# A change to a kernel

A Trainium2 kernel in raw Bass. Each change is traced through the code before it is run; then its result is given, and at the end why.

## The inputs

From the reference program:

~~~python
kernel_name = 'mk_conv_seq_d1_conv_nchw128_1b53e5'
~~~

The reference program's inputs, by name, type and shape:

~~~text
x: float32 [16, 128, 64, 64]
L0_conv_fc1_w: float32 [256, 128]
L0_conv_fc1_b: float32 [256]
L0_conv_dw_w: float32 [256, 1, 3, 3]
L0_conv_dw_b: float32 [256]
L0_conv_in_proj_w: float32 [512, 256]
L0_conv_in_proj_b: float32 [512]
L0_conv_x_proj_w: float32 [2, 48, 256]
L0_conv_dt_proj_w: float32 [2, 256, 16]
L0_conv_dt_proj_b: float32 [2, 256]
L0_conv_A_log: float32 [2, 256, 16]
L0_conv_Ds: float32 [2, 256]
L0_conv_out_norm_w: float32 [256]
L0_conv_out_norm_b: float32 [256]
L0_conv_out_proj_w: float32 [256, 256]
L0_conv_out_proj_b: float32 [256]
L0_conv_norm_w: float32 [256]
L0_conv_norm_b: float32 [256]
L0_conv_fc2_w: float32 [128, 256]
L0_conv_fc2_b: float32 [128]
~~~

## The kernel

This version passes the check below. Parts that the changes do not touch are left out, as marked.

~~~python
from contextlib import ExitStack
import numpy as np
import concourse.bass as bass
from concourse import mybir
ALU = mybir.AluOpType
ACT = mybir.ActivationFunctionType
F32 = mybir.dt.float32
BF16 = mybir.dt.bfloat16
IMAGES, DIM, H, W = 16, 128, 64, 64
P = 128
INNER, STATES, RANK, DIRS = 256, 16, 16, 2
HALVES = INNER // P
TOKENS = H * W
WIN = 512
WINS = TOKENS // WIN
BLOCKS = WIN // P
HALF = WIN // 2
PRES = TOKENS // HALF
ROWS = HALF // W
STEPS = DIRS * WINS
TAPS = 9
PARTS = 3
SPREAD = PARTS * STATES
C_AT, DT_AT = 64, 96
LOW = DT_AT + RANK
EPS = 1e-6
RING = 4
LAG = 3
C_PAIRS = 4
C_RING = 2 * C_PAIRS
EXP_CAP = 40.0
LN_EXP_SET = "natural_log_exp_and_others"
SILU_SET = "silu_and_others"
class Step:
    def __init__(self, b, k, w, parity, first_image, last_image):
        self.b, self.k, self.w, self.parity = b, k, w, parity
        self.s = b * STEPS + k * WINS + w
        self.static_w = w if isinstance(w, int) else None
        w0 = self.static_w
        self.first = first_image and k == 0 and w0 == 0
        self.last = last_image and k == 1 and w0 == WINS - 1
        self.pre = not last_image
        self.pre_index = (b + 1) * PRES + k * WINS + w
# ... lines 44 to 53 left out
        self.keep_y0 = self.left == 0
        self.keep_window = WINS - 1 if (k == 1 and w0 == 0) else w - 1
# ... lines 56 to 63 left out
            self.post1 = w0 == 0 and not first_image
            self.post2 = w0 in (0, 1) and not first_image
            self.p1 = b * WINS - 1
            self.p1_window = 0
            self.p2 = b * WINS - 2 + w
            self.p2_window = 1 - w if w0 in (0, 1) else 0
        self.post1_before = (k == 1 and (w0 is None or w0 >= 2)) or (k == 0 and w0 in (0, 1) and not first_image)
        self.p1_before = self.p2
def walk(engine, do_step):
    def image(b, first, last):
        for k in range(DIRS):
            head = WINS if first and k == 1 else 2
            for w in range(head):
                do_step(Step(b, k, w, w % 2, first, last))
            if head < WINS:
                with engine.Fori(1, WINS // 2 - 1) as j:
                    for par in range(2):
                        do_step(Step(b, k, 2 * j + par, par, first, last))
                for w in range(WINS - 2, WINS):
                    do_step(Step(b, k, w, w % 2, first, last))
    image(0, True, False)
    with engine.Fori(1, IMAGES - 1) as b:
        image(b, False, False)
    image(IMAGES - 1, False, True)
def blocks_of(window):
    if isinstance(window, int):
        return slice(window * BLOCKS, (window + 1) * BLOCKS)
    return bass.ds(window * BLOCKS, BLOCKS)
def wait(engine, sem, value):
    if isinstance(value, int) and value <= 0:
        return
    engine.wait_ge(sem, value)
def build(nc, d):
    ctx = ExitStack()
    with ctx:
        def sb(name, shape, dt=F32):
            return ctx.enter_context(nc.sbuf_tensor(name, shape, dt))
        def ps(name, shape):
            return ctx.enter_context(nc.psum_tensor(name, shape, F32))
        def sem(name):
            return ctx.enter_context(nc.semaphore(name))
        x_flat = d["x"].rearrange("b c h w -> b c (h w)")
        out_flat = d["out"].rearrange("b c h w -> b c (h w)")
        c_dram = nc.dram_tensor("c_scratch", (2, STATES, WIN), F32, kind="Internal").ap()
        xi_dram = nc.dram_tensor("xi_scratch", (IMAGES, P, HALVES, TOKENS), F32, kind="Internal").ap()
        z_dram = nc.dram_tensor("z_scratch", (IMAGES, P, HALVES, TOKENS), F32, kind="Internal").ap()
# ... lines 110 to 119 left out
        dt_b = sb("dt_b", [P, HALVES])
        A = sb("A", [P, DIRS, HALVES, STATES])
        D = sb("D", [P, DIRS, HALVES])
# ... lines 123 to 144 left out
        dt_lin = sb("dt_lin", [P, HALVES, WIN])
        dt_exp = sb("dt_exp", [P, HALVES, WIN])
# ... lines 147 to 152 left out
        y0 = sb("y0", [P, TOKENS // P, INNER])
        yt = sb("yt", [P, BLOCKS, INNER])
        gated = sb("gated", [P, HALVES, WIN])
        z_in = sb("z_in", [P, HALVES, WIN])
# ... lines 157 to 173 left out
        y_bank = ps("y_bank", [P, BLOCKS, INNER])
        post_bank = ps("post_bank", [P, WIN])
        pre_bank = ps("pre_bank", [P, WIN])
# ... lines 177 to 197 left out
        s_y = sem("y_added")
        s_skip = sem("skip_ready")
        s_skip_y = sem("skip_added")
        s_y0 = sem("y0_saved")
        s_yt = sem("y_total_ready")
        s_low = sem("low_ranks_ready")
        s_high = sem("part_high_ready")
        s_lowr = sem("low_rows_copied")
        s_sub = sem("part_subtracted")
        s_mid = sem("part_mid_ready")
        s_parts = sem("parts_ready")
        s_dtp = sem("dt_projected")
        s_lin = sem("dt_linear_copied")
        s_cap = sem("dt_capped")
        s_e = sem("dt_exp_ready")
        s_ln = sem("dt_log_ready")
        s_dt = sem("dt_ready")
        s_dtx = sem("dtx_ready")
        s_conv = sem("conv_ready")
        s_hid = sem("hidden_ready")
        s_xip = sem("xi_projected")
        s_zp = sem("z_projected")
        s_xia = sem("xi_ready")
        s_za = sem("z_ready")
# ... lines 222 to 228 left out
        s_g = sem("norm1_affine_done")
        s_gz = sem("gated_ready")
        s_op = sem("out_projected")
        s_o = sem("out_projection_copied")
# ... lines 233 to 257 left out
        SETUP_DVE = 9
        block = ctx.enter_context(nc.Block())
        @block.sync
        def _(sp):
            for where, what in constants:
                sp.dma_start(where, what).then_inc(s_const, 16)
            def ahead(*values):
                for v in values:
                    if isinstance(v, bass.AP):
                        sp.lower_ap_dma(v)
                    elif not isinstance(v, int):
                        sp.lower_val(v)
# ... lines 270 to 287 left out
            def store_pre(q, b, hw):
                tok = slice(hw * HALF, (hw + 1) * HALF)
                xi_to, z_to = xi_dram[b, :, :, tok], z_dram[b, :, :, tok]
                ahead(q + 1, xi_to, z_to)
                wait(sp, s_xia, q + 1)
                sp.dma_start(xi_to, xi_out[:, :, :]).then_inc(s_xi_st, 16)
                wait(sp, s_za, q + 1)
                sp.dma_start(z_to, z_out[:, :, :]).then_inc(s_z_st, 16)
            def load_window(s1, b, k, win, par, skips=0):
                src = xi_dram[b, :, :, win * WIN:(win + 1) * WIN]
                stored = 16 * (b * PRES + 2 * win + 2)
                ahead(skips, stored, s1 - 1, 2 * s1, 2 * (s1 - 1), src)
                wait(sp, s_skip, skips)
                wait(sp, s_xi_st, stored)
                wait(sp, s_dtx, 2 * (s1 - 1))
                wait(sp, s_low, s1 - 1)
                wait(sp, s_lin, 2 * s1)
                sp.dma_start(xi[par][:, :, :], src).then_inc(s_xi_in, 16)
                sp.dma_start(low_w[:, :, :], d["low_w"][k].rearrange("(a p) n -> p a n", p=P)).then_inc(s_xi_in, 16)
                sp.dma_start(dt_w[DT_AT:LOW, :], d["dt_w_t"][k]).then_inc(s_xi_in, 16)
                sp.dma_start(dt_b[:, :], d["dt_b"][k]).then_inc(s_xi_in, 16)
            def load_z(p, b, win):
                src = z_dram[b, :, :, win * WIN:(win + 1) * WIN]
                stored = 16 * (b * PRES + 2 * win + 2)
                ahead(p, stored, src)
                wait(sp, s_gz, p)
                wait(sp, s_z_st, stored)
                sp.dma_start(z_in[:, :, :], src).then_inc(s_z_in, 16)
            def load_x(p, b, win):
                src = x_flat[b, :, win * WIN:(win + 1) * WIN]
                ahead(p, src)
                wait(sp, s_res, p)
                sp.dma_start(x_in[:, :], src).then_inc(s_x_in, 16)
            def store_out(p, b, win):
                to = out_flat[b, :, win * WIN:(win + 1) * WIN]
                ahead(p + 1, to)
                wait(sp, s_res, p + 1)
                sp.dma_start(to, result[:, :]).then_inc(s_out_st, 16)
# ... lines 326 to 329 left out
            def image(b, first, last):
                for i in range(STEPS):
                    k, w = divmod(i, WINS)
                    s = b * STEPS + i
                    q = (b + 1) * PRES + i
                    skips = b * WINS + max(0, i - WINS)
                    if i + 1 < STEPS:
                        k1, w1 = divmod(i + 1, WINS)
                        load_window(s + 1, b, k1, w1 if k1 == 0 else WINS - 1 - w1, (i + 1) % 2, skips)
                    elif not last:
                        load_window(s + 1, b + 1, 0, 0, 0, skips)
                    if k == 1 and w >= 1:
                        load_z(b * WINS + w - 1, b, WINS - w)
                    if k == 1 and w >= 2:
                        load_x(b * WINS + w - 2, b, WINS + 1 - w)
                    if not first and i == 0:
                        load_z(b * WINS - 1, b - 1, 0)
                    if not first and i < 2:
                        load_x(b * WINS - 2 + i, b - 1, 1 - i)
                    if not last:
                        load_pre(q, b + 1, i)
                    if i == 0:
                        if not first:
                            store_pre(q - 1, b, PRES - 1)
                    elif not last:
                        store_pre(q - 1, b + 1, i - 1)
                    if k == 1 and w >= 2:
                        store_out(b * WINS + w - 2, b, WINS + 1 - w)
                    if not first and i < 2:
                        store_out(b * WINS - 2 + i, b - 1, 1 - i)
# ... lines 360 to 372 left out
        def _(pe):
            mm = nc.tensor.matmul
            def turn(out, in_, start):
                return mm(out, in_, ident[:, :], is_transpose=True, start=start, stop=True, skip_group_check=True)
# ... lines 377 to 392 left out
            def in_proj(bank, base, a, done):
                out = bank[:, a * HALF:(a + 1) * HALF]
                cols = slice(base + a * P, base + (a + 1) * P)
                for c in range(HALVES):
                    mm(out, in_w[:, c, cols], hidden[:, c, :], start=(c == 0), stop=False)
                last = mm(out, in_b[:, cols], ones[:, :], start=False, stop=True)
                if a == HALVES - 1:
                    last.then_inc(done, 1)
            def low_ranks(s1, par):
                pe.wait_ge(s_xi_in, 64 * (s1 + 1))
                for c in range(HALVES):
                    last = mm(pre_bank[0:LOW, :], low_w[:, c, :], xi[par][:, c, :], start=(c == 0), stop=(c == HALVES - 1))
                last.then_inc(s_low, 1)
            def subtract(s1, i):
                if i == 0:
                    pe.wait_ge(s_lowr, s1 + 1)
                    pe.wait_ge(s_high, s1 + 1)
                else:
                    pe.wait_ge(s_mid, s1 + 1)
                part = part_high if i == 0 else part_mid
                mm(pre_bank[0:LOW, :], minus[:, i, :], part[:, :], start=False, stop=True,
                   skip_group_check=True).then_inc(s_sub, 1)
            def dt_proj(s1, a):
                if a == 0:
                    pe.wait_ge(s_parts, s1 + 1)
                else:
                    pe.wait_ge(s_lin, 2 * s1 + 1)
                mm(pre_bank[:, :], dt_w[DT_AT:LOW, a * P:(a + 1) * P], low_rows[DT_AT:LOW, :],
                   start=True, stop=True).then_inc(s_dtp, 1)
            def spread_b(s, n, par):
                if n == 0:
                    pe.wait_ge(s_parts, s + 1)
                wait(pe, s_u0, s * STATES + n - 1)
                mm(b_bank[n % 2][:, :], select[:, n, :], parts[par][:, :], start=True, stop=True).then_inc(s_b, 1)
            def add_y(s, n, left, st):
                pe.wait_ge(s_hc, s * STATES + n + 1)
                if n == 0:
                    if left == 0:
                        pe.wait_ge(s_y0, st.kept_before + 1)
                    elif left == 1:
                        pe.wait_ge(s_yt, st.p1 + 1)
                for a in range(HALVES):
                    for j in range(BLOCKS):
                        last = turn(y_bank[:, j, a * P:(a + 1) * P], hc[:, n % RING, a, j * P:(j + 1) * P],
                                    start=(n == 0 and a == 0 and j % 2 == 0))
                last.then_inc(s_y, 1)
            def add_skip(count):
                pe.wait_ge(s_skip, count)
                for a in range(HALVES):
                    for j in range(BLOCKS):
                        last = turn(y_bank[:, j, a * P:(a + 1) * P], skip[:, a, j * P:(j + 1) * P], start=False)
                last.then_inc(s_skip_y, 1)
            def turn1(p, a):
                if a == 0:
                    pe.wait_ge(s_norm[0], p + 1)
                else:
                    pe.wait_ge(s_g, 2 * p + 1)
                for j in range(BLOCKS):
                    last = turn(post_bank[:, j * P:(j + 1) * P], yt[:, j, a * P:(a + 1) * P], start=True)
                last.then_inc(s_t1, 1)
            def out_proj(p, a, jj):
                if jj == 0:
                    if a == 0:
                        pe.wait_ge(s_gz, p + 1)
                    else:
                        pe.wait_ge(s_o, 2 * p + 1)
                j = 2 * a + jj
                out = post_bank[:, jj * INNER:(jj + 1) * INNER]
                for c in range(HALVES):
                    mm(out, gated[:, c, j * P:(j + 1) * P], out_w[:, c, :], start=(c == 0), stop=False)
                last = mm(out, ones[:, 0:P], out_b[:, :], start=False, stop=True)
                if jj == 1:
                    last.then_inc(s_op, 1)
            def turn2(p, a):
                if a == 0:
                    pe.wait_ge(s_norm[1], p + 1)
                else:
                    pe.wait_ge(s_ot, 2 * p + 1)
                for j in range(BLOCKS):
                    last = turn(post_bank[:, j * P:(j + 1) * P], o[:, j, a * P:(a + 1) * P], start=True)
                last.then_inc(s_t2, 1)
            def fc2(p):
                pe.wait_ge(s_ot, 2 * p + 2)
                for c in range(HALVES):
                    last = mm(post_bank[:, :], fc2_w[:, c, :], o_t[:, c, :], start=(c == 0), stop=(c == HALVES - 1))
                last.then_inc(s_fc2, 1)
            pe.wait_ge(s_setup_dve, SETUP_DVE)
            pe.wait_ge(s_setup_act, 3)
            def pre_alone(q):
                pe.wait_ge(s_halo, 48 * (q + 1))
                wait(pe, s_xia, q)
                conv(q, 0, HALVES * (TAPS + 1))
                pe.wait_ge(s_hid, q + 1)
                for a in range(HALVES):
                    in_proj(pre_bank, 0, a, s_xip)
                wait(pe, s_za, q)
                for a in range(HALVES):
                    in_proj(post_bank, INNER, a, s_zp)
# ... lines 491 to 493 left out
            pe.wait_ge(s_xia, PRES)
            pe.wait_ge(s_za, PRES)
            low_ranks(0, 0)
            subtract(0, 0)
# ... lines 498 to 501 left out
            def step(st):
                s, par, nxt = st.s, st.parity, 1 - st.parity
                for n in range(STATES):
                    if n + 1 < STATES:
                        spread_b(s, n + 1, par)
                    elif not st.last:
                        spread_b(s + 1, 0, nxt)
                    if n in (2, 3) and st.finish:
                        if n == 2 and st.post1_before:
                            pe.wait_ge(s_o, 2 * st.p1_before + 2)
                        in_proj(post_bank, INNER, n - 2, s_zp)
                    if n >= LAG:
                        add_y(s, n - LAG, st.left, st)
                    elif not st.first:
                        add_y(s - 1, STATES - LAG + n, None, st)
                    if st.k == 1 and n == 5:
                        add_skip(st.b * WINS + st.w + 1)
                    if not st.last:
                        if n == 4:
                            if st.finish:
                                pe.wait_ge(s_xia, st.pre_index)
                            low_ranks(s + 1, nxt)
                        if n in (5, 6):
                            subtract(s + 1, n - 5)
                        if n in (7, 8):
                            dt_proj(s + 1, n - 7)
                    if st.pre:
                        if n == 9:
                            pe.wait_ge(s_halo, 48 * (st.pre_index + 1))
                            pe.wait_ge(s_lin, 2 * (s + 1) + 2)
                        if 9 <= n < 13:
                            conv(st.pre_index, 5 * (n - 9), 5 * (n - 8))
                        if n in (14, 15):
                            if n == 14:
                                pe.wait_ge(s_hid, st.pre_index + 1)
                            in_proj(pre_bank, 0, n - 14, s_xip)
                    if n < 2 and st.post1_before:
                        out_proj(st.p1_before, 1, n)
                    if st.post2:
                        if n == 6:
                            if st.finish:
                                pe.wait_ge(s_za, st.pre_index)
                            turn2(st.p2, 0)
                        if n == 7:
                            turn2(st.p2, 1)
                        if n == 8:
                            fc2(st.p2)
                    if st.post1:
                        if n == 10:
                            if st.post2:
                                pe.wait_ge(s_res, st.p2 + 1)
                            elif st.finish:
                                pe.wait_ge(s_za, st.pre_index)
                            turn1(st.p1, 0)
                        if n == 11:
                            turn1(st.p1, 1)
                        if n in (13, 14):
                            out_proj(st.p1, 0, n - 13)
            walk(pe, step)
            end = IMAGES * WINS
            s_end = IMAGES * STEPS
            for n in range(STATES - LAG, STATES):
                add_y(s_end - 1, n, None, None)
            out_proj(end - 2, 1, 0)
            out_proj(end - 2, 1, 1)
            for p in (end - 2, end - 1):
                if p == end - 1:
                    pe.wait_ge(s_res, p)
                    turn1(p, 0)
                    turn1(p, 1)
                    for a in range(2):
                        out_proj(p, a, 0)
                        out_proj(p, a, 1)
                else:
                    pe.wait_ge(s_o, 2 * p + 2)
                turn2(p, 0)
                turn2(p, 1)
                fc2(p)
        @block.scalar
        def _(act):
            run = nc.scalar.activation
            nc.scalar.preload_act_table_set(LN_EXP_SET)
            act.wait_ge(s_const, 16 * len(constants))
            run(A[:, :, :, :], A[:, :, :, :], ACT.Exp).then_inc(s_setup_act, 1)
            nc.scalar.copy(select[:, :, :], select_f32).then_inc(s_setup_act, 1)
            nc.scalar.copy(minus[:, :, :], minus_f32).then_inc(s_setup_act, 1)
            def silu_hidden(q):
                act.wait_ge(s_conv, q + 1)
                run(hidden[:, :, :], pre_bank[:, :].rearrange("p (a n) -> p a n", a=HALVES), ACT.Silu).then_inc(s_hid, 1)
            def silu_xi_z(q):
                act.wait_ge(s_xip, q + 1)
                wait(act, s_xi_st, 16 * q)
                run(xi_out[:, :, :], pre_bank[:, :].rearrange("p (a n) -> p a n", a=HALVES), ACT.Silu).then_inc(s_xia, 1)
                act.wait_ge(s_zp, q + 1)
                wait(act, s_z_st, 16 * q)
                run(z_out[:, :, :], post_bank[:, :].rearrange("p (a n) -> p a n", a=HALVES), ACT.Silu).then_inc(s_za, 1)
            def split_high(s1, par):
                act.wait_ge(s_low, s1 + 1)
                wait(act, s_cst, 16 * s1)
                wait(act, s_dtp, 2 * s1)
                nc.scalar.copy(low_rows[C_AT:LOW, :], pre_bank[C_AT:LOW, :]).then_inc(s_lowr, 1)
                wait(act, s_sub, 2 * s1)
                nc.scalar.copy(part_high[:, :], pre_bank[0:SPREAD, :]).then_inc(s_high, 1)
                act.wait_ge(s_lowr, s1 + 1)
                for i in range(C_PAIRS):
                    wait(act, s_c[i], 32 * (s1 - 1))
                nc.scalar.dma_start(c_dram[par], low_rows[C_AT:C_AT + STATES, :]).then_inc(s_cst, 16)
            def split_mid(s1):
                act.wait_ge(s_sub, 2 * s1 + 1)
                nc.scalar.copy(part_mid[:, :], pre_bank[0:SPREAD, :]).then_inc(s_mid, 1)
            def split_low(s1, par):
                act.wait_ge(s_sub, 2 * s1 + 2)
                nc.scalar.copy(parts[par][:, :], pre_bank[0:SPREAD, :]).then_inc(s_parts, 1)
            def load_c(s1, par, m):
                act.wait_ge(s_cst, 16 * (s1 + 1))
                wait(act, s_hc, s1 * STATES + 2 * m + 2 - C_RING)
                at = 2 * (m % C_PAIRS)
                src = c_dram[par:par + 1, 2 * m:2 * m + 2, :].broadcast_to((P, 2, WIN))
                nc.scalar.dma_start(c_rows[:, at:at + 2, :], src).then_inc(s_c[m % C_PAIRS], 16)
            def dt_linear(s1, a):
                act.wait_ge(s_dtp, 2 * s1 + a + 1)
                if a == 0:
                    wait(act, s_dt, s1)
                run(dt_lin[:, a, :], pre_bank[:, :], ACT.Identity, bias=dt_b[:, a:a + 1]).then_inc(s_lin, 1)
            def dt_softplus(s1):
                act.wait_ge(s_cap, s1 + 1)
                run(dt_exp[:, :, :], dt_exp[:, :, :], ACT.Exp).then_inc(s_e, 1)
                act.wait_ge(s_e, s1 + 1)
                run(dt_exp[:, :, :], dt_exp[:, :, :], ACT.Ln, bias=1.0).then_inc(s_ln, 1)
            def decays(st, n):
                s = st.s
                if n == 0:
                    act.wait_ge(s_dt, s + 1)
                wait(act, s_h, s * STATES + n - RING + 1)
                for a in range(HALVES):
                    last = run(decay[:, n % RING, a, :], dt[st.parity][:, a, :], ACT.Exp, scale=A[:, st.k, a, n:n + 1])
                last.then_inc(s_decay, 1)
            def affine1(p, a):
                act.wait_ge(s_t1, 2 * p + a + 1)
                run(gated[:, a, :], post_bank[:, :], ACT.Identity, bias=norm1_b[:, a:a + 1],
                    scale=norm1_w[:, a:a + 1]).then_inc(s_g, 1)
            def copy_o(p, a):
                act.wait_ge(s_op, 2 * p + a + 1)
                nc.scalar.copy(o[:, 2 * a:2 * a + 2, :], post_bank[:, :].rearrange("p (j n) -> p j n", j=2)).then_inc(s_o, 1)
            def copy_ot(p, a):
                act.wait_ge(s_t2, 2 * p + a + 1)
                if a == 0:
                    wait(act, s_fc2, p)
                nc.scalar.copy(o_t[:, a, :], post_bank[:, :]).then_inc(s_ot, 1)
            def normalize(i, buf, p):
                act.wait_ge(s_shift[i], p + 1)
                for j in range(BLOCKS):
                    last = run(buf[:, j, :], buf[:, j, :], ACT.Identity, bias=shift[i][:, j:j + 1], scale=rstd[i][:, j:j + 1])
                last.then_inc(s_norm[i], 1)
# ... lines 656 to 671 left out
            def step(st):
# ... lines 673 to 675 left out
                for n in range(STATES):
# ... lines 677 to 684 left out
                    if n == 0 and st.k == 1:
                        wait(act, s_skip_y, st.b * WINS + st.w)
                        act.wait_ge(s_xi_in, 64 * (s + 1))
                        for a in range(HALVES):
                            last = run(skip[:, a, :], xi[par][:, a, :], ACT.Copy, scale=D_sum[:, a:a + 1])
                        last.then_inc(s_skip, 1)
                    if n == 1 and st.post1_before:
                        copy_o(st.p1_before, 1)
                    if n == 2 and st.keep_y0:
                        act.wait_ge(s_y, s * STATES)
                        wait(act, s_yt, st.b * WINS)
                        nc.scalar.copy(y0[:, blocks_of(st.keep_window), :], y_bank[:, :, :]).then_inc(s_y0, 1)
                    if n == 3 and st.finish:
                        nc.scalar.preload_act_table_set(SILU_SET)
                        silu_xi_z(st.pre_index - 1)
                        nc.scalar.preload_act_table_set(LN_EXP_SET)
                    if not st.last:
                        if n == 4:
                            split_high(s + 1, nxt)
                        if n == 5:
                            split_mid(s + 1)
                        if n == 6:
                            split_low(s + 1, nxt)
                        if n == 7:
                            dt_linear(s + 1, 0)
                        if n == 8:
                            dt_linear(s + 1, 1)
                        if n == 10:
                            dt_softplus(s + 1)
                    if st.post2:
                        if n == 5:
                            normalize(1, o, st.p2)
                        if n == 6:
                            copy_ot(st.p2, 0)
                        if n == 7:
                            copy_ot(st.p2, 1)
                    if st.post1:
                        if n == 8:
                            normalize(0, yt, st.p1)
                        if n == 10:
                            affine1(st.p1, 0)
                        if n == 11:
                            affine1(st.p1, 1)
                    if st.pre and n == 13:
                        nc.scalar.preload_act_table_set(SILU_SET)
                        silu_hidden(st.pre_index)
                        nc.scalar.preload_act_table_set(LN_EXP_SET)
                    if st.post1 and n == 14:
                        copy_o(st.p1, 0)
            walk(act, step)
            end = IMAGES * WINS
            copy_o(end - 2, 1)
            normalize(0, yt, end - 1)
            for p in (end - 2, end - 1):
                if p == end - 1:
                    affine1(p, 0)
                    affine1(p, 1)
                    copy_o(p, 0)
                    copy_o(p, 1)
                normalize(1, o, p)
                copy_ot(p, 0)
                copy_ot(p, 1)
        @block.vector
        def _(dve):
            V = nc.vector
# ... lines 750 to 753 left out
            V.tensor_tensor(conv_w[:, :, :], dw_all, fc1_t.rearrange("p (t n) -> p t n", t=1).broadcast_to((P, TAPS, INNER)),
                            ALU.mult).then_inc(s_setup_dve, 1)
            V.tensor_tensor(edge_w[:, :], edge_w[:, :], edge_scale, ALU.mult).then_inc(s_setup_dve, 1)
            V.tensor_tensor(D_sum[:, :], D[:, 0, :], D[:, 1, :], ALU.add).then_inc(s_setup_dve, 1)
            dve.wait_ge(s_setup_act, 1)
            V.tensor_scalar(A[:, :, :, :], A[:, :, :, :], -1.0, None, ALU.mult).then_inc(s_setup_dve, 1)
            dve.wait_ge(s_setup_pe, 1)
            V.tensor_tensor(fc2_b[:, :], post_bank[:, 0:1], fc2_b_in, ALU.add).then_inc(s_setup_dve, 1)
            V.tensor_tensor(fc2_w[:, :, :], fc2_w[:, :, :],
                            norm2_w[:, :].rearrange("p (a n) -> p a n", n=1).broadcast_to((P, HALVES, DIM)),
                            ALU.mult).then_inc(s_setup_dve, 1)
            dve.wait_ge(s_setup_dve, SETUP_DVE)
            def dt_cap(s1):
                dve.wait_ge(s_lin, 2 * s1 + 2)
                V.tensor_scalar(dt_exp[:, :, :], dt_lin[:, :, :], EXP_CAP, None, ALU.min).then_inc(s_cap, 1)
            def dt_max(s1, par):
                dve.wait_ge(s_ln, s1 + 1)
                V.tensor_tensor(dt[par][:, :, :], dt_exp[:, :, :], dt_lin[:, :, :], ALU.max).then_inc(s_dt, 1)
            def norm_stats(i, src, p):
                for j in range(BLOCKS):
                    V.bn_stats(stats[i][:, j, :], src[:, j, :]).then_inc(s_stat[i], 1)
            def norm_moments(i, p):
                dve.wait_ge(s_stat[i], BLOCKS * (p + 1))
                V.memset(var_eps[i][:, :], EPS).then_inc(s_ve[i], 1)
                for j in range(BLOCKS):
                    V.bn_aggr(moments[i][:, j, :], stats[i][:, j, :]).then_inc(s_mom[i], 1)
            def norm_var(i, p):
                dve.wait_ge(s_ve[i], 2 * p + 1)
                dve.wait_ge(s_mom[i], BLOCKS * (p + 1))
                V.tensor_tensor(var_eps[i][:, :], var_eps[i][:, :], moments[i][:, :, 1], ALU.add).then_inc(s_ve[i], 1)
            def norm_shift(i, p):
                dve.wait_ge(s_rstd[i], p + 1)
                wait(dve, s_norm[i], p)
                V.scalar_tensor_tensor(out=shift[i][:, :], in0=moments[i][:, :, 0], scalar=-1.0, in1=rstd[i][:, :],
                                       op0=ALU.mult, op1=ALU.mult).then_inc(s_shift[i], 1)
            def total_y(s, p, window):
                dve.wait_ge(s_y, s * STATES)
                dve.wait_ge(s_skip_y, p + 1)
                wait(dve, s_t1, 2 * p)
                dve.wait_ge(s_y0, p + 1)
                V.tensor_tensor(yt[:, :, :], y_bank[:, :, :], y0[:, blocks_of(window), :],
                                ALU.add).then_inc(s_yt, 1)
            def finish_out(p):
                dve.wait_ge(s_fc2, p + 1)
                dve.wait_ge(s_x_in, 16 * (p + 1))
                wait(dve, s_out_st, 16 * p)
                V.scalar_tensor_tensor(out=result[:, :], in0=post_bank[:, :], scalar=fc2_b[:, 0:1], in1=x_in[:, :],
                                       op0=ALU.add, op1=ALU.add).then_inc(s_res, 1)
            dt_cap(0)
            dt_max(0, 0)
            def step(st):
                s, par, nxt, k = st.s, st.parity, 1 - st.parity, st.k
                way = slice(None) if k == 0 else slice(WIN - 1, None, -1)
                end = WIN - 1 if k == 0 else 0
                def make_u(n, a, done):
                    V.tensor_tensor(u_bank[a][:, :], dtx[par][:, a, :], b_bank[n % 2][:, :], ALU.mult).then_inc(done, 1)
                def scan(n, a, done):
                    V.tensor_tensor_scan(h[:, n % RING, a, way], decay[:, n % RING, a, way], u_bank[a][:, way],
                                         0.0 if st.static_w == 0 else carry[:, n, a:a + 1],
                                         ALU.mult, ALU.add).then_inc(done, 1)
                def keep_carry(n, step_of):
                    dve.wait_ge(s_h, step_of * STATES + n + 1)
                    V.tensor_copy(carry[:, n - RING + 1:n + 1, :], h[:, :, :, end]).then_inc(s_carry, 1)
                kept = s * (STATES // RING - 1) + (st.b * DIRS + k) * (WINS - 1) + st.w
                for n in range(STATES):
# ... lines 819 to 824 left out
                    wait(dve, s_h, count)
                    if n == 0 and st.static_w != 0:
                        keep_carry(STATES - 1, s - 1)
                    if n and n % RING == 0:
                        keep_carry(n - 1, s)
                    make_u(n, 0, s_u0)
                    if not st.last:
                        if n == 9:
                            dt_cap(s + 1)
                        if n == 11:
                            dt_max(s + 1, nxt)
                    if st.post2:
                        if n == 3:
                            norm_moments(1, st.p2)
                        if n == 5:
                            norm_shift(1, st.p2)
                        if n == 10:
                            finish_out(st.p2)
                    if st.post1:
                        if n == 4:
                            norm_moments(0, st.p1)
                        if n == 6:
                            norm_shift(0, st.p1)
                    dve.wait_ge(s_u1, count + 1)
                    dve.wait_ge(s_decay, count + 1)
                    wait(dve, s_hc, count - RING + 1)
                    wait(dve, s_carry, kept + n // RING)
                    scan(n, 1, s_h1)
                    dve.wait_ge(s_u0, count + 1)
                    scan(n, 0, s_h)
                    if n == 2 and st.post1:
                        total_y(s, st.p1, st.p1_window)
                    if n == 2 and st.post2:
                        dve.wait_ge(s_o, 2 * st.p2 + 2)
                        norm_stats(1, o, st.p2)
                    if n == 3 and st.post2:
                        norm_var(1, st.p2)
                    if n == 3 and st.post1:
                        dve.wait_ge(s_yt, st.p1 + 1)
                        norm_stats(0, yt, st.p1)
                    if n == 4 and st.post1:
                        norm_var(0, st.p1)
            walk(dve, step)
            end = IMAGES * WINS
            total_y(IMAGES * STEPS, end - 1, 0)
            dve.wait_ge(s_yt, end)
            norm_stats(0, yt, end - 1)
            norm_moments(0, end - 1)
            norm_var(0, end - 1)
            norm_shift(0, end - 1)
            for p in (end - 2, end - 1):
                dve.wait_ge(s_o, 2 * p + 2)
                norm_stats(1, o, p)
                norm_moments(1, p)
# ... lines 879 to 881 left out
        @block.gpsimd
        def _(pool):
            G = nc.gpsimd
            def inverse_root(i, p):
                pool.wait_ge(s_ve[i], 2 * p + 2)
                G.tensor_tensor(rstd[i][:, :], var_eps[i][:, :], minus_half[:, :], ALU.pow).then_inc(s_rstd[i], 1)
            def gate(p):
                pool.wait_ge(s_g, 2 * p + 2)
                pool.wait_ge(s_z_in, 16 * (p + 1))
                G.tensor_tensor(gated[:, :, :], gated[:, :, :], z_in[:, :, :], ALU.mult).then_inc(s_gz, 1)
            def dt_times_x(s1, par, a):
                if a == 0:
                    pool.wait_ge(s_xi_in, 64 * (s1 + 1))
                    pool.wait_ge(s_dt, s1 + 1)
                G.tensor_tensor(dtx[par][:, a, :], dt[par][:, a, :], xi[par][:, a, :], ALU.mult).then_inc(s_dtx, 1)
            pool.wait_ge(s_setup_dve, SETUP_DVE)
            for a in range(HALVES):
                dt_times_x(0, 0, a)
            def step(st):
                for n in range(STATES):
                    count = st.s * STATES + n
                    pool.wait_ge(s_h, count + 1)
                    if n % 2 == 0:
                        pool.wait_ge(s_c[n // 2 % C_PAIRS], 16 * (2 * st.s + n // C_RING + 1))
                    wait(pool, s_y, count - RING + 1)
                    G.tensor_tensor(hc[:, n % RING, :, :], h[:, n % RING, :, :],
                                    c_rows[:, n % C_RING, :].rearrange("p (a n) -> p a n", a=1).broadcast_to((P, HALVES, WIN)),
                                    ALU.mult).then_inc(s_hc, 1)
                    if st.post2 and n == 3:
                        inverse_root(1, st.p2)
                    if st.post1 and n == 4:
                        inverse_root(0, st.p1)
                    if st.post1 and n == 11:
                        gate(st.p1)
                    if not st.last and n in (12, 14):
                        dt_times_x(st.s + 1, 1 - st.parity, (n - 12) // 2)
            walk(pool, step)
            end = IMAGES * WINS
            inverse_root(0, end - 1)
            inverse_root(1, end - 2)
            gate(end - 1)
            inverse_root(1, end - 1)
def edge_table():
    inside = np.ones((PRES, TAPS + 1, ROWS, W), np.float32)
    for tap in range(TAPS):
        dy, dx = divmod(tap, 3)
        if dy == 0:
            inside[0, tap, 0, :] = 0
        if dy == 2:
            inside[PRES - 1, tap, ROWS - 1, :] = 0
        if dx == 0:
            inside[:, tap, :, 0] = 0
        if dx == 2:
            inside[:, tap, :, W - 1] = 0
    return inside.reshape(PRES, TAPS + 1, HALF)
def select_table():
    table = np.zeros((SPREAD, STATES, P), np.float32)
    for r in range(SPREAD):
        table[r, r % STATES, :] = 1
    return table.reshape(SPREAD, STATES * P)
def minus_table():
    table = np.zeros((SPREAD, 2, LOW), np.float32)
    for i in range(2):
        for r in range((i + 1) * STATES, SPREAD):
            table[r, i, r] = -1
    return table.reshape(SPREAD, 2 * LOW)
def kernel(**inputs):
# ... lines 949 to 952 left out
    B, C = xw[:, RANK:RANK + STATES, :], xw[:, RANK + STATES:, :]
# ... lines 954 to 984 left out
    for name, a in arrays.items():
        a = np.ascontiguousarray(a)
        feed[f"in_{name}"] = a
        d[name] = nc.dram_tensor(f"in_{name}", a.shape, mybir.dt.from_np(a.dtype), kind="ExternalInput").ap()
    d["out"] = nc.dram_tensor("out_0", (IMAGES, DIM, H, W), F32, kind="ExternalOutput").ap()
# ... lines 990 to 993 left out
~~~

## The check

Each version is built for the chip and then run in the instruction-level simulator with its race detector on. The run must end, and the outputs must be finite and agree with the reference within bounds. A version can fail by a data race, a semaphore race, a deadlock, NaN or inf, wrong values, a read of memory that it has not written, or a refusal by the build. The simulator fills memory that was never written with NaN and refuses most reads of bytes that still belong to an earlier tile.

## Change 1, to the kernel above

~~~diff
--- before.py
+++ after.py
@@ -28,7 +28,6 @@
 LAG = 3
 C_PAIRS = 4
 C_RING = 2 * C_PAIRS
-EXP_CAP = 40.0
 LN_EXP_SET = "natural_log_exp_and_others"
 SILU_SET = "silu_and_others"
 class Step:
@@ -67,8 +66,6 @@
             self.p1_window = 0
             self.p2 = b * WINS - 2 + w
             self.p2_window = 1 - w if w0 in (0, 1) else 0
-        self.post1_before = (k == 1 and (w0 is None or w0 >= 2)) or (k == 0 and w0 in (0, 1) and not first_image)
-        self.p1_before = self.p2
 def walk(engine, do_step):
     def image(b, first, last):
         for k in range(DIRS):
@@ -207,8 +204,8 @@
         s_mid = sem("part_mid_ready")
         s_parts = sem("parts_ready")
         s_dtp = sem("dt_projected")
-        s_lin = sem("dt_linear_copied")
-        s_cap = sem("dt_capped")
+        s_lin = sem("dt_linear_parts")
+        s_abs = sem("dt_abs_ready")
         s_e = sem("dt_exp_ready")
         s_ln = sem("dt_log_ready")
         s_dt = sem("dt_ready")
@@ -309,8 +306,8 @@
             def load_z(p, b, win):
                 src = z_dram[b, :, :, win * WIN:(win + 1) * WIN]
                 stored = 16 * (b * PRES + 2 * win + 2)
-                ahead(p, stored, src)
-                wait(sp, s_gz, p)
+                ahead(2 * p, stored, src)
+                wait(sp, s_gz, 2 * p)
                 wait(sp, s_z_st, stored)
                 sp.dma_start(z_in[:, :, :], src).then_inc(s_z_in, 16)
             def load_x(p, b, win):
@@ -453,7 +450,7 @@
             def out_proj(p, a, jj):
                 if jj == 0:
                     if a == 0:
-                        pe.wait_ge(s_gz, p + 1)
+                        pe.wait_ge(s_gz, 2 * p + 2)
                     else:
                         pe.wait_ge(s_o, 2 * p + 1)
                 j = 2 * a + jj
@@ -506,15 +503,19 @@
                         spread_b(s, n + 1, par)
                     elif not st.last:
                         spread_b(s + 1, 0, nxt)
-                    if n in (2, 3) and st.finish:
-                        if n == 2 and st.post1_before:
-                            pe.wait_ge(s_o, 2 * st.p1_before + 2)
-                        in_proj(post_bank, INNER, n - 2, s_zp)
+                    if n < 2 and st.finish:
+                        if n == 0 and st.post2:
+                            pe.wait_ge(s_g, 2 * st.p2 + 2)
+                        in_proj(post_bank, INNER, n, s_zp)
+                    if n in (2, 3, 4, 5) and st.post2:
+                        if n == 2 and st.finish:
+                            pe.wait_ge(s_za, st.pre_index)
+                        out_proj(st.p2, (n - 2) // 2, n % 2)
                     if n >= LAG:
                         add_y(s, n - LAG, st.left, st)
                     elif not st.first:
                         add_y(s - 1, STATES - LAG + n, None, st)
-                    if st.k == 1 and n == 5:
+                    if st.k == 1 and n == 6:
                         add_skip(st.b * WINS + st.w + 1)
                     if not st.last:
                         if n == 4:
@@ -535,45 +536,37 @@
                             if n == 14:
                                 pe.wait_ge(s_hid, st.pre_index + 1)
                             in_proj(pre_bank, 0, n - 14, s_xip)
-                    if n < 2 and st.post1_before:
-                        out_proj(st.p1_before, 1, n)
                     if st.post2:
-                        if n == 6:
-                            if st.finish:
-                                pe.wait_ge(s_za, st.pre_index)
+                        if n == 9:
+                            pe.wait_ge(s_o, 2 * st.p2 + 2)
                             turn2(st.p2, 0)
-                        if n == 7:
+                        if n == 10:
                             turn2(st.p2, 1)
-                        if n == 8:
+                        if n == 11:
                             fc2(st.p2)
                     if st.post1:
-                        if n == 10:
+                        if n == 13:
                             if st.post2:
                                 pe.wait_ge(s_res, st.p2 + 1)
                             elif st.finish:
                                 pe.wait_ge(s_za, st.pre_index)
                             turn1(st.p1, 0)
-                        if n == 11:
+                        if n == 14:
                             turn1(st.p1, 1)
-                        if n in (13, 14):
-                            out_proj(st.p1, 0, n - 13)
             walk(pe, step)
             end = IMAGES * WINS
             s_end = IMAGES * STEPS
             for n in range(STATES - LAG, STATES):
                 add_y(s_end - 1, n, None, None)
-            out_proj(end - 2, 1, 0)
-            out_proj(end - 2, 1, 1)
             for p in (end - 2, end - 1):
                 if p == end - 1:
                     pe.wait_ge(s_res, p)
                     turn1(p, 0)
                     turn1(p, 1)
-                    for a in range(2):
-                        out_proj(p, a, 0)
-                        out_proj(p, a, 1)
-                else:
-                    pe.wait_ge(s_o, 2 * p + 2)
+                for a in range(2):
+                    out_proj(p, a, 0)
+                    out_proj(p, a, 1)
+                pe.wait_ge(s_o, 2 * p + 2)
                 turn2(p, 0)
                 turn2(p, 1)
                 fc2(p)
@@ -622,10 +615,11 @@
                 act.wait_ge(s_dtp, 2 * s1 + a + 1)
                 if a == 0:
                     wait(act, s_dt, s1)
-                run(dt_lin[:, a, :], pre_bank[:, :], ACT.Identity, bias=dt_b[:, a:a + 1]).then_inc(s_lin, 1)
+                run(dt_exp[:, a, :], pre_bank[:, :], ACT.Abs, bias=dt_b[:, a:a + 1]).then_inc(s_abs, 1)
+                run(dt_lin[:, a, :], pre_bank[:, :], ACT.Relu, bias=dt_b[:, a:a + 1]).then_inc(s_lin, 1)
             def dt_softplus(s1):
-                act.wait_ge(s_cap, s1 + 1)
-                run(dt_exp[:, :, :], dt_exp[:, :, :], ACT.Exp).then_inc(s_e, 1)
+                act.wait_ge(s_abs, 2 * s1 + 2)
+                run(dt_exp[:, :, :], dt_exp[:, :, :], ACT.Exp, scale=-1.0).then_inc(s_e, 1)
                 act.wait_ge(s_e, s1 + 1)
                 run(dt_exp[:, :, :], dt_exp[:, :, :], ACT.Ln, bias=1.0).then_inc(s_ln, 1)
             def decays(st, n):
@@ -688,8 +682,8 @@
                         for a in range(HALVES):
                             last = run(skip[:, a, :], xi[par][:, a, :], ACT.Copy, scale=D_sum[:, a:a + 1])
                         last.then_inc(s_skip, 1)
-                    if n == 1 and st.post1_before:
-                        copy_o(st.p1_before, 1)
+                    if n in (3, 5) and st.post2:
+                        copy_o(st.p2, (n - 3) // 2)
                     if n == 2 and st.keep_y0:
                         act.wait_ge(s_y, s * STATES)
                         wait(act, s_yt, st.b * WINS)
@@ -709,38 +703,32 @@
                             dt_linear(s + 1, 0)
                         if n == 8:
                             dt_linear(s + 1, 1)
-                        if n == 10:
+                        if n == 9:
                             dt_softplus(s + 1)
                     if st.post2:
-                        if n == 5:
+                        if n == 8:
                             normalize(1, o, st.p2)
-                        if n == 6:
+                        if n == 9:
                             copy_ot(st.p2, 0)
-                        if n == 7:
+                        if n == 10:
                             copy_ot(st.p2, 1)
-                    if st.post1:
-                        if n == 8:
-                            normalize(0, yt, st.p1)
-                        if n == 10:
-                            affine1(st.p1, 0)
-                        if n == 11:
-                            affine1(st.p1, 1)
+                    if st.post1 and n == 12:
+                        normalize(0, yt, st.p1)
                     if st.pre and n == 13:
                         nc.scalar.preload_act_table_set(SILU_SET)
                         silu_hidden(st.pre_index)
                         nc.scalar.preload_act_table_set(LN_EXP_SET)
-                    if st.post1 and n == 14:
-                        copy_o(st.p1, 0)
+                    if st.post1 and n in (13, 14):
+                        affine1(st.p1, n - 13)
             walk(act, step)
             end = IMAGES * WINS
-            copy_o(end - 2, 1)
             normalize(0, yt, end - 1)
             for p in (end - 2, end - 1):
                 if p == end - 1:
                     affine1(p, 0)
                     affine1(p, 1)
-                    copy_o(p, 0)
-                    copy_o(p, 1)
+                copy_o(p, 0)
+                copy_o(p, 1)
                 normalize(1, o, p)
                 copy_ot(p, 0)
                 copy_ot(p, 1)
@@ -763,12 +751,10 @@
                             norm2_w[:, :].rearrange("p (a n) -> p a n", n=1).broadcast_to((P, HALVES, DIM)),
                             ALU.mult).then_inc(s_setup_dve, 1)
             dve.wait_ge(s_setup_dve, SETUP_DVE)
-            def dt_cap(s1):
+            def dt_sum(s1, par):
+                dve.wait_ge(s_ln, s1 + 1)
                 dve.wait_ge(s_lin, 2 * s1 + 2)
-                V.tensor_scalar(dt_exp[:, :, :], dt_lin[:, :, :], EXP_CAP, None, ALU.min).then_inc(s_cap, 1)
-            def dt_max(s1, par):
-                dve.wait_ge(s_ln, s1 + 1)
-                V.tensor_tensor(dt[par][:, :, :], dt_exp[:, :, :], dt_lin[:, :, :], ALU.max).then_inc(s_dt, 1)
+                V.tensor_tensor(dt[par][:, :, :], dt_exp[:, :, :], dt_lin[:, :, :], ALU.add).then_inc(s_dt, 1)
             def norm_stats(i, src, p):
                 for j in range(BLOCKS):
                     V.bn_stats(stats[i][:, j, :], src[:, j, :]).then_inc(s_stat[i], 1)
@@ -799,8 +785,7 @@
                 wait(dve, s_out_st, 16 * p)
                 V.scalar_tensor_tensor(out=result[:, :], in0=post_bank[:, :], scalar=fc2_b[:, 0:1], in1=x_in[:, :],
                                        op0=ALU.add, op1=ALU.add).then_inc(s_res, 1)
-            dt_cap(0)
-            dt_max(0, 0)
+            dt_sum(0, 0)
             def step(st):
                 s, par, nxt, k = st.s, st.parity, 1 - st.parity, st.k
                 way = slice(None) if k == 0 else slice(WIN - 1, None, -1)
@@ -828,18 +813,13 @@
                     if n and n % RING == 0:
                         keep_carry(n - 1, s)
                     make_u(n, 0, s_u0)
-                    if not st.last:
-                        if n == 9:
-                            dt_cap(s + 1)
-                        if n == 11:
-                            dt_max(s + 1, nxt)
+                    if n == 10 and not st.last:
+                        dt_sum(s + 1, nxt)
                     if st.post2:
-                        if n == 3:
+                        if n == 6:
                             norm_moments(1, st.p2)
-                        if n == 5:
+                        if n == 8:
                             norm_shift(1, st.p2)
-                        if n == 10:
-                            finish_out(st.p2)
                     if st.post1:
                         if n == 4:
                             norm_moments(0, st.p1)
@@ -852,18 +832,22 @@
                     scan(n, 1, s_h1)
                     dve.wait_ge(s_u0, count + 1)
                     scan(n, 0, s_h)
-                    if n == 2 and st.post1:
-                        total_y(s, st.p1, st.p1_window)
-                    if n == 2 and st.post2:
-                        dve.wait_ge(s_o, 2 * st.p2 + 2)
-                        norm_stats(1, o, st.p2)
-                    if n == 3 and st.post2:
-                        norm_var(1, st.p2)
-                    if n == 3 and st.post1:
-                        dve.wait_ge(s_yt, st.p1 + 1)
-                        norm_stats(0, yt, st.p1)
-                    if n == 4 and st.post1:
-                        norm_var(0, st.p1)
+                    if st.post1:
+                        if n == 2:
+                            total_y(s, st.p1, st.p1_window)
+                        if n == 3:
+                            dve.wait_ge(s_yt, st.p1 + 1)
+                            norm_stats(0, yt, st.p1)
+                        if n == 4:
+                            norm_var(0, st.p1)
+                    if st.post2:
+                        if n == 5:
+                            dve.wait_ge(s_o, 2 * st.p2 + 2)
+                            norm_stats(1, o, st.p2)
+                        if n == 6:
+                            norm_var(1, st.p2)
+                        if n == 12:
+                            finish_out(st.p2)
             walk(dve, step)
             end = IMAGES * WINS
             total_y(IMAGES * STEPS, end - 1, 0)
@@ -885,10 +869,10 @@
             def inverse_root(i, p):
                 pool.wait_ge(s_ve[i], 2 * p + 2)
                 G.tensor_tensor(rstd[i][:, :], var_eps[i][:, :], minus_half[:, :], ALU.pow).then_inc(s_rstd[i], 1)
-            def gate(p):
-                pool.wait_ge(s_g, 2 * p + 2)
+            def gate(p, a):
+                pool.wait_ge(s_g, 2 * p + 1 + a)
                 pool.wait_ge(s_z_in, 16 * (p + 1))
-                G.tensor_tensor(gated[:, :, :], gated[:, :, :], z_in[:, :, :], ALU.mult).then_inc(s_gz, 1)
+                G.tensor_tensor(gated[:, a, :], gated[:, a, :], z_in[:, a, :], ALU.mult).then_inc(s_gz, 1)
             def dt_times_x(s1, par, a):
                 if a == 0:
                     pool.wait_ge(s_xi_in, 64 * (s1 + 1))
@@ -907,20 +891,21 @@
                     G.tensor_tensor(hc[:, n % RING, :, :], h[:, n % RING, :, :],
                                     c_rows[:, n % C_RING, :].rearrange("p (a n) -> p a n", a=1).broadcast_to((P, HALVES, WIN)),
                                     ALU.mult).then_inc(s_hc, 1)
-                    if st.post2 and n == 3:
-                        inverse_root(1, st.p2)
+                    if st.post2 and n < 2:
+                        gate(st.p2, n)
                     if st.post1 and n == 4:
                         inverse_root(0, st.p1)
-                    if st.post1 and n == 11:
-                        gate(st.p1)
-                    if not st.last and n in (12, 14):
-                        dt_times_x(st.s + 1, 1 - st.parity, (n - 12) // 2)
+                    if st.post2 and n == 6:
+                        inverse_root(1, st.p2)
+                    if not st.last and n in (11, 12):
+                        dt_times_x(st.s + 1, 1 - st.parity, n - 11)
             walk(pool, step)
             end = IMAGES * WINS
             inverse_root(0, end - 1)
-            inverse_root(1, end - 2)
-            gate(end - 1)
-            inverse_root(1, end - 1)
+            for p in (end - 2, end - 1):
+                gate(p, 0)
+                gate(p, 1)
+                inverse_root(1, p)
 def edge_table():
     inside = np.ones((PRES, TAPS + 1, ROWS, W), np.float32)
     for tap in range(TAPS):
~~~

### Trace

1. Hunks, in order.
- `EXP_CAP`, `post1_before`, `p1_before` are removed; `s_cap` becomes `s_abs`.
- `load_z` waits `s_gz` at `2 * p`; `gate(p, a)` increments twice per window, per half of `gated`.
- PE `out_proj` waits `s_gz` at `2 * p + 2`. The z projection into `post_bank` moves from n 2,3 to 0,1. `out_proj(st.p2, ..)` sits at n 2..5, `add_skip` at n 6, `turn2`/`fc2` at 9,10,11, `turn1` at 13,14; the epilogue is rearranged.
- ACT: `dt_linear` writes Abs into `dt_exp` and Relu into `dt_lin`; Exp takes scale -1; `copy_o` at n 3,5; `dt_softplus` at 9; `normalize(1)` at 8; `copy_ot` at 9,10; `normalize(0)` at 12; `affine1` at 13,14.
- DVE: `dt_sum` at n 10 replaces `dt_cap` and `dt_max`; stats for `o` at 5, moments and variance at 6, shift at 8, `finish_out` at 12.
- Pool: `gate` at n 0,1, `inverse_root(1)` at 6, `dt_times_x` at 11,12.

2. Is the new softplus right? relu(v) + ln(1 + exp(-|v|)) equals softplus(v) for either sign, and the exponent never exceeds 0, so the cap is not needed. The Trainium skill's ScalarE page says an ACTIVATE computes func(scale * in + bias) and that cheap functions such as relu and abs are filler in every table set, so both names are legal there. Values agree.

3. Do `dt_exp` and `dt_lin` have their orders? Abs for s1 is behind `wait(act, s_dt, s1)` at a = 0, so `dt_sum` of s1-1 has read both. Exp waits `s_abs` at 2*s1+2, Ln waits `s_e`, `dt_sum` waits `s_ln` and `s_lin`. `dt_proj(s1, 1)` overwrites `pre_bank` after `s_lin` 2*s1+1, the Relu behind the Abs in ACT's strict FIFO. `dt[nxt]` is overwritten at DVE n 10, after `s_decay` of step s was met, so the Exp reads of step s-1 are over. These orders hold.

4. Does the moved `dt_times_x` read early? Pool n 11 waits `s_dt` at s+2, set by `dt_sum(s + 1)` at DVE n 10; Pool's n 11 waits for `s_h` of n 11, which is later on DVE anyway. No cycle here.

5. `s_gz` counts. Window p ends at 2p+2. `load_z(p)` waits 2p, both gates of p-1. `out_proj(p, 0)` waits 2p+2. For p = 0: 0 and 2; for p = 5: 10 and 12; for p = 127: 254 and 256. In a step with `post2` where `load_z(p1)` is issued, `gate(p2, 1)` with p2 = p1-1 runs at Pool n 1 and depends on z_in of p2, loaded a step before. The counts match.

6. `post_bank` before the new early z projection. With `post2`, PE n 0 waits `s_g` at 2*p2+2, so `affine1` has read the bank. At k = 0, w = 2 of a later image, a step without `post2`, the last reader is `finish_out` at DVE n 12 of the step before. PE n 0 first issues `spread_b(s, 1)`, which waits `s_u0` at s*16, the make_u of n 15 on DVE, behind `finish_out` in that FIFO. That place closes.

7. What then happens between the z projection and `out_proj` in the same bank? PE n 0,1 project z and raise `s_zp` to pre_index. PE n 2, with `post2` and `finish`, executes
`pe.wait_ge(s_za, st.pre_index)`
and then `out_proj(st.p2, 0, 0)`; n 3 issues `out_proj(st.p2, 0, 1)`, whose last matmul raises `s_op` to 2*p2+1. So `s_op` cannot reach 2*p2+1 before `s_za` reaches pre_index.

8. Who raises `s_za` to pre_index? Only `silu_xi_z(q)` increments it among the printed lines, and its call is
`if n == 3 and st.finish:` ... `silu_xi_z(st.pre_index - 1)`.
With q = pre_index - 1 the increment takes the count from pre_index - 1 to pre_index. Lines 656 to 671 are left out; they precede ACT's `step`, and PE's prologue waits `s_za` at PRES, which is where those calls account for the first 16. Step 0's pre_index is 16.

9. Where does ACT stand when it should make that call? In ACT's `step` the order inside one n is: skip at n 0, then
`if n in (3, 5) and st.post2: copy_o(st.p2, (n - 3) // 2)`,
then the `keep_y0` copy, then `if n == 3 and st.finish`. So at n 3 `copy_o(p2, 0)` comes first, and it begins with `act.wait_ge(s_op, 2 * p + a + 1)`, that is 2*p2+1. ACT has one in-order instruction stream, so `silu_xi_z` cannot be issued past that wait.

10. Run a concrete step: image 0, k = 1, w = 2, s = 10, p2 = 0. pre_index = 16 + 8 + 2 = 26.
- Before: `s_za` is 25, `s_op` is 0.
- Pool n 0,1: `gate(0, 0)`, `gate(0, 1)`; `s_gz` = 2.
- PE n 0,1: z projection, `s_zp` = 26. PE n 2: waits `s_za` >= 26.
- ACT n 3: `copy_o(0, 0)` waits `s_op` >= 1.
- `s_op` needs `out_proj(0, 0, 1)`, behind PE's wait. `s_za` 26 needs `silu_xi_z(25)`, behind ACT's wait.
Neither wait can be met. The previous form avoided this: its `copy_o` at ACT n 1 concerned a projection PE issued before its z projection.

11. Can such a step be absent? The definitions of `finish` and of `post2` for k = 1 are in the left-out part of `__init__`. The printed lines pin them well enough: SP calls `store_pre(q - 1, b + 1, i - 1)` in every step i >= 1 of a non-last image and waits `s_xia` at q, which only a `finish` step supplies; `load_x` and `store_out` for window w-2 at `k == 1 and w >= 2` need a `post2` there. Both flags therefore hold at s = 10. The diff itself also nests each flag under the other. For a later non-last image the pair occurs again at k = 0, w = 0 and 1.

12. Do the others escape? PE stuck at n 2 stops `add_y` and `spread_b`, hence Pool and DVE within a few states; DVE's n 5 would also wait `s_o` 2*p2+2. SP has no increment for `s_za` or `s_op`. Nothing external breaks the cycle.

13. Remaining places, briefly. `add_skip` at n 6 still follows the `start` turns of `add_y(s, 0)` at PE n 3. The later chain, shift at DVE 8, `normalize` at ACT 8, `turn2` at PE 9, `copy_ot` at ACT 9, `finish_out` at DVE 12, `turn1` at PE 13, runs forward: `dt_softplus` precedes `copy_ot` in ACT n 9, so `dt_sum` is not held. In the epilogue, Pool's `gate(end - 2, ..)` precedes PE's `out_proj(end - 2, ..)` without a cycle.

14. Weighing: the only fault found is the cycle PE waits `s_za`, ACT waits `s_op`, first at s = 10 and on every schedule, since both engines reach their waits by program order. Nothing met in the steps before it looks like a race or a wrong value. The forecast is a deadlock.

Verdict before the run: it deadlocks (chance of passing: 3 in 100).

### Result

The version deadlocked.

~~~text
DeadlockException: Deadlock detected!
simulate(): machine quiescent with 7 timeline(s) still parked — deadlock:
  Core 0: ACT waits for PE, PE waits for ACT.
  The program has branches, so an instruction said to be still to come may never run.
  Core 0: ACT is stuck at I-13021 (TensorCopy, kernel.py:639): out_projected (Sem163) is 0 and must be >= 1. PE I-3541 (Matmult, kernel.py:460) would add 1, but comes 15 instructions after I-3524, where PE is stuck; 39 more instructions would add to it.
  Core 0: PE is stuck at I-3524 (EventSemaphore, just before kernel.py:459): z_ready (Sem147) is 25 and must be >= 26. ACT I-13028 (Activation, kernel.py:590) would add 1, but comes 5 instructions after I-13021, where ACT is stuck; 18 more instructions would add to it.
  Core 0: SP is stuck at I-379 (DMACopy, kernel.py:290): xi_ready (Sem146) is 25 and must be >= 26. ACT I-13025 (Activation, kernel.py:587) would add 1, but comes 3 instructions after I-13021, where ACT is stuck; 18 more instructions would add to it.
  Core 0: DVE is stuck at I-19665 (EventSemaphore, just before kernel.py:780): y_added (Sem124) is 159 and must be >= 160. PE I-3536 (Matmult, kernel.py:373) would add 1, but comes 11 instructions after I-3524, where PE is stuck; 480 more instructions would add to it.
  Core 0: PL is stuck at I-28462 (EventSemaphore, just before kernel.py:891): h_ready (Sem121) is 163 and must be >= 164. DVE I-19679 (TensorScalarPtr, kernel.py:796) would add 1, but comes 9 instructions after I-19665, where DVE is stuck; 476 more instructions would add to it.
~~~

## Trying a fix

Step 10: ACT at 13021 is `copy_o` needing `s_op` 1, PE at 3524 needs `s_za` 26; the rest follow. Lifting `silu_xi_z` only above `copy_o` leaves ACT's n 2 `keep_y0` wait for `s_y`, behind PE's wait, likely at k = 0, w = 1; n 2, ahead of both, cures both.

~~~diff
--- before.py
+++ after.py
@@ -683,4 +683,8 @@
                             last = run(skip[:, a, :], xi[par][:, a, :], ACT.Copy, scale=D_sum[:, a:a + 1])
                         last.then_inc(s_skip, 1)
+                    if n == 2 and st.finish:
+                        nc.scalar.preload_act_table_set(SILU_SET)
+                        silu_xi_z(st.pre_index - 1)
+                        nc.scalar.preload_act_table_set(LN_EXP_SET)
                     if n in (3, 5) and st.post2:
                         copy_o(st.p2, (n - 3) // 2)
@@ -689,8 +693,4 @@
                         wait(act, s_yt, st.b * WINS)
                         nc.scalar.copy(y0[:, blocks_of(st.keep_window), :], y_bank[:, :, :]).then_inc(s_y0, 1)
-                    if n == 3 and st.finish:
-                        nc.scalar.preload_act_table_set(SILU_SET)
-                        silu_xi_z(st.pre_index - 1)
-                        nc.scalar.preload_act_table_set(LN_EXP_SET)
                     if not st.last:
                         if n == 4:
~~~

PE n 0 and 1 raise `s_zp` without the new ACT work, and `s_xip` and the store counts come from the step before. So `s_za` arrives, PE n 2 issues `out_proj` and the last `add_y`, and `keep_y0` passes before `copy_o`. The semaphore counts stay the same. The remaining risk is a later bank or epilogue order that the early stop hid, or a left-out line; this weighs little, since the later chain recounts forward. Chance of passing: 88 in 100.

The patched version passed the check.

The run confirms that the check passes with `silu_xi_z` at n 2; the patched version was not run on a chip. The patch cures the cycle. It gives up the `y0` copy ahead of the SiLU work in steps with `keep_y0` but no `post2`. The `keep_y0` deadlock at k = 0, w = 1 rests on left-out definitions, and no run tested it alone. Issuing PE's n 2 `add_y` before its `s_za` wait, with `silu_xi_z` above `copy_o` at n 3, is another untested place.

## Why change 1 failed

Each engine executes its own stream in order, so a wait also holds back every increment placed after it. The Trainium skill's PSUM page gives ScalarE a strict FIFO queue and has MATMULs start in program order, so a chip would be expected to hang too (not run). In the passing kernel ACT ran `copy_o(st.p1_before, 1)` at n 1, for a projection PE issued before its z projection.

The trace in hindsight. The forecast was right. Steps 7 to 10 decided it, and the message prints the values they derive.

Steps 8 and 11 rested partly on left-out lines: the `s_za` count from ACT's prologue, and the definitions of `finish` and `post2`, inferred from SP's calls. The result settles both for s = 10: `z_ready` stands at 25, PE is parked at the wait that only a step with `post2` and `finish` executes, and `y_added` must reach 160, which is 10 * 16. Step 12 expected DVE to stop within a few states; the message has it at `total_y` in n 2, before the n 5 wait that the step mentions.

The patched version passed, which agrees with steps 2 to 6 and 13: the run met no second fault in the softplus, the counts or the later chain.

To carry over. When work or waits are reordered on any engine, list the waits and increments of the engines involved in program order, for each combination of flags that occurs. Check that no wait stands ahead, in its own stream, of an increment that must come before the one it waits for.
